# A change to a kernel

A Trainium2 kernel in raw Bass. Each change is traced through the code before it is run; then its result is given, and at the end why.

## The inputs

The reference program's inputs, by name, type and shape:

~~~text
L0_attn_x: float32 [2, 2048, 128]
L0_attn_time_mix_k: float32 [128]
L0_attn_time_mix_v: float32 [128]
L0_attn_time_mix_r: float32 [128]
L0_attn_time_decay: float32 [128]
L0_attn_time_first: float32 [128]
L0_attn_Wk: float32 [128, 128]
L0_attn_Wv: float32 [128, 128]
L0_attn_Wr: float32 [128, 128]
L0_attn_Wo: float32 [128, 128]
L0_attn_ln_w: float32 [128]
L0_attn_ln_b: float32 [128]
L0_ffn_slot_init: float32 [64, 128]
L0_ffn_w1: float32 [256, 64]
L0_ffn_b1: float32 [64]
L0_ffn_w2: float32 [64, 64]
L0_ffn_b2: float32 [64]
L0_ffn_tau: float32 [1]
L0_ffn_Wih: float32 [384, 128]
L0_ffn_Whh: float32 [384, 128]
L0_ffn_bih: float32 [384]
L0_ffn_bhh: float32 [384]
L0_ffn_wq: float32 [128, 32]
L0_ffn_bq: float32 [32]
L0_ffn_wk: float32 [128, 32]
L0_ffn_bk: float32 [32]
L0_ffn_wv: float32 [128, 128]
L0_ffn_bv: float32 [128]
L0_ffn_ln_g: float32 [128]
L0_ffn_ln_b: float32 [128]
L0_ffn_wvp: float32 [128, 128]
L0_ffn_bvp: float32 [128]
L0_ffn_wo: float32 [128, 128]
L0_ffn_bo: float32 [128]
L1_attn_w_rms_mix: float32 [128]
L1_attn_Wg: float32 [128, 128]
L1_attn_bg: float32 [128]
L1_attn_Wv: float32 [128, 128]
L1_attn_bv: float32 [128]
L1_attn_Wd: float32 [128, 128]
L1_attn_bd: float32 [128]
L1_attn_w_rms_attn: float32 [128]
L1_attn_Wqkv: float32 [384, 128]
L1_attn_Wo: float32 [128, 128]
L1_attn_w_rms_ffn: float32 [128]
L1_attn_Wgate: float32 [512, 128]
L1_attn_Wup: float32 [512, 128]
L1_attn_Wout: float32 [128, 512]
L1_ffn_router_ln_scale: float32 [128]
L1_ffn_router_ln_bias: float32 [128]
L1_ffn_router_w: float32 [8, 128]
L1_ffn_router_b: float32 [8]
L1_ffn_expert_ln_scale: float32 [8, 128]
L1_ffn_expert_ln_bias: float32 [8, 128]
L1_ffn_w1: float32 [8, 512, 128]
L1_ffn_b1: float32 [8, 512]
L1_ffn_w2: float32 [8, 128, 512]
L1_ffn_b2: float32 [8, 128]
~~~

## The kernel

This version passes the check below. Parts that the changes do not touch are left out, as marked.

~~~python
from contextlib import ExitStack
import concourse.bass as bass
from concourse import mybir
P = 128
F32 = mybir.dt.float32
BF16 = mybir.dt.bfloat16
U32 = mybir.dt.uint32
I32 = mybir.dt.int32
ALU = mybir.AluOpType
ACT = mybir.ActivationFunctionType
AX_X = mybir.AxisListType.X
B, T, C = 2, 2048, 128
NTOK = B * T
NT = NTOK // P
TG = 4
GW = TG * P
NG = NT // TG
QT = NT // 4
GB = NG // B
SLOTS = 64
NH, DH, DHP = 16, 8, 9
# ... lines 22 to 24 left out
DFF, NF = 512, 4
E = 8
TOP = 2
BT = 2
BW = BT * P
NBLK = TOP * NTOK // BW + E
XTILES = BT * (NBLK + 1)
XW = C + 2
PAD_ID = TOP * NTOK
NEG = -1.0e30
ROOTS = ([("x", 0), ("x", 1), ("xn", 0), ("x", 2), ("xn", 1), ("x", 3), ("xn", 2), ("xn", 3), ("slots", 0)]
         + [("x1", 0), ("x1", 1), ("x1n", 0), ("x1", 2), ("x1n", 1), ("x1", 3), ("x1n", 2), ("x1n", 3)]
         + [("x2", q) for q in range(4)] + [("x3", q) for q in range(4)])
LN_EPS, RMS_EPS, MOE_EPS = 1e-5, 1e-6, 1e-6
HQ = 4
NQ = NH // HQ
R3 = 3
# ... lines 42 to 47 left out
COLS = [("mk", 1), ("mv", 1), ("mr", 1), ("decay", 1), ("first", 1), ("ln_w", 1), ("ln_b", 1), ("bvp", 1),
# ... lines 49 to 52 left out
def root_no(of, q):
    return ROOTS.index((of, q)) + 1
def quarter(q):
    return slice(q * QT, (q + 1) * QT)
# ... lines 57 to 62 left out
def build(nc, x, mat0, mat1, mat2, cols, rows, w2s, bqk, b1s, moe_w1, moe_w2, moe_b2, ids, out):
# ... lines 64 to 70 left out
    q_dram = nc.dram_tensor("q_parts", [3, NH, DH, NTOK], BF16, kind="Internal").ap()
    k_dram = nc.dram_tensor("k_parts", [3, NH, DH, NTOK], BF16, kind="Internal").ap()
    xs_dram = nc.dram_tensor("x_sorted", [XTILES * P, XW], F32, kind="Internal").ap()
    y_dram = nc.dram_tensor("y_by_choice", [PAD_ID + NTOK + XTILES * P, C], F32, kind="Internal").ap()
    with ExitStack() as ctx:
        def sb(name, shape, dt=F32):
            return ctx.enter_context(nc.sbuf_tensor(name, shape, dt))
        def sem(name):
            return ctx.enter_context(nc.semaphore(name))
        M0, M1, M2 = sb("M0", [P, n0]), sb("M1", [P, n1]), sb("M2", [P, n2])
        CO, RO = sb("CO", [P, ncol]), sb("RO", [P, nrow])
        W2S, BQK, B1S = sb("W2S", [64, 64]), sb("BQK", [32, 2]), sb("B1S", [64, 1])
        B2E = sb("B2E", [E, P])
        ACC = sb("ACC", [P, NT, C])
        XN = sb("XN", [P, NT, C + 1])
        BIG = sb("BIG", [P, 4 * NTOK])
        SM = sb("SM", [P, 4096])
        m0 = {k: M0[:, a:b] for k, (a, b) in p0.items()}
        m1 = {k: M1[:, a:b] for k, (a, b) in p1.items()}
        m2 = {k: M2[:, a:b] for k, (a, b) in p2.items()}
        co = {k: CO[:, a:b] for k, (a, b) in pc.items()}
# ... lines 92 to 97 left out
        VE2, RS2 = sb("VE2", [P, NT]), sb("RS2", [P, NT])
# ... lines 99 to 103 left out
        bank = [PS[:, i, :] for i in range(8)]
        bank4 = [b.rearrange("p (t c) -> p t c", t=TG) for b in bank]
# ... lines 106 to 124 left out
        ld_m0, ld_x, ld_m1, ld_m2 = sem("ld_m0"), [sem(f"ld_x{i}") for i in range(4)], sem("ld_m1"), sem("ld_m2")
        ld_small = sem("ld_small")
        ld_w1, ld_w2, x3_added = sem("ld_w1"), sem("ld_w2"), sem("x3_added")
        dve_step, act_step, pool_step = sem("dve_step"), sem("act_step"), sem("pool_step")
        nb_ready, xn_quarter, xn_added, dif_ready = sem("nb_ready"), sem("xn_quarter"), sem("xn_added"), sem("dif_ready")
        alpha_max, alpha_exp, alpha_ready = sem("alpha_max"), sem("alpha_exp"), sem("alpha_ready")
        var_ready, rstd_ready = sem("var_ready"), sem("rstd_ready")
# ... lines 132 to 137 left out
        pre_mm, col_ready = sem("pre_mm"), sem("col_ready")
# ... lines 139 to 169 left out
        XL = BIG[:, 0:NT * XW].rearrange("p (t c) -> p t c", t=NT)
        XLT = BIG[:, NT * XW:NT * XW + NTOK]
        o = NTOK + B * (T + 1) + 2 + NT * SLOTS
        XR = BIG[:, o:o + NT * P].rearrange("p (t c) -> p t c", t=NT)
# ... lines 174 to 181 left out
        alphaT_ready, alphaTs_ready, o_ready, x1_ready = sem("alphaT_ready"), sem("alphaTs_ready"), sem("o_ready"), sem("x1_ready")
        xr2_ready, tr_ready, trs_ready = sem("xr2_ready"), sem("tr_ready"), sem("trs_ready")
# ... lines 184 to 188 left out
        part = [[SM[:, 1024 + 768 * i + 256 * j:1280 + 768 * i + 256 * j].bitcast(BF16) for j in range(3)] for i in range(2)]
        part2 = [[R2[:, 768 * i + 256 * j:768 * i + 256 * j + 256].bitcast(BF16) for j in range(3)] for i in range(2)]
# ... lines 191 to 194 left out
        x3_ready, x3T_ready, x3Ts_ready = sem("x3_ready"), sem("x3T_ready"), sem("x3Ts_ready")
        qkv_ready, q_split, k_split, v_copied = sem("qkv_ready"), sem("q_split"), sem("k_split"), sem("v_copied")
        q_out, k_out = [sem("q_out0"), sem("q_out1")], [sem("k_out0"), sem("k_out1")]
        o = NT * XW
# ... lines 199 to 203 left out
        assert o <= 4 * NTOK
        FN = 11
        SM2 = sb("SM2", [P, (2 + 3 * R3 - 8) * 512])
# ... lines 207 to 213 stand in the diff
        aoT = [R2[:, 1280 + P * i:1280 + P * i + P] for i in range(2)]
        ot_copied, o_turned, zero_bank = sem("ot_copied"), sem("o_turned"), sem("zero_bank")
        NGT_t = sb("NGT", [P, HQ * P])
        NGT = NGT_t[:, :].rearrange("p (h k) -> p h k", h=HQ)
        PSQ = [PS[:, 2 * r:2 * r + 2, :].rearrange("p b (h k) -> p (b h) k", h=2) for r in range(2)]
        zero_col = cst[:, 4:5]
# ... lines 220 to 225 left out
        vd_ready, ao_ready, aoT_ready, aoTs_ready, at_ready, x3_done = sem("vd_ready"), sem("ao_ready"), sem("aoT_ready"), sem("aoTs_ready"), sem("at_ready"), sem("x3_done")
        XF = BIG[:, NTOK:2 * NTOK].rearrange("p (t c) -> p t c", t=NT)
# ... lines 228 to 234 left out
        MW1 = BIG[:, 0:NTOK].rearrange("p (e h) -> p e h", e=E)
        MW2 = BIG[:, 3 * NTOK:4 * NTOK].rearrange("p (e f d) -> p e f d", e=E, f=NF)
        o = 2 * NTOK
        HE = BIG[:, o:o + NF * BW].rearrange("p (f t) -> p f t", f=NF)
        o += NF * BW
        XTS = BIG[:, o:o + BW]
        o += BW
        XI = BIG[:, o:o + BT * XW].rearrange("p (t c) -> p t c", t=BT)
        o += BT * XW
        YB = [BIG[:, o + P * i:o + P * i + P] for i in range(BT)]
# ... lines 245 to 251 stand in the diff
        LE = sb("LE", [P, NT, E])
        OH = [sb("OH0", [P, NT, E]), sb("OH1", [P, NT, E])]
        CUM = sb("CUM", [P, E, NT])
        POS = sb("POS", [P, NT, E])
        ONE = sb("ONE", [P, NT])
        CMP = sb("CMP", [P, E, NTOK // BW])
        NBL, BI, BS = sb("NBL", [P, E]), sb("BI", [P, E]), sb("BS", [P, E])
        BII = sb("BII", [P, E], I32)
        PJ, PJI = sb("PJ", [P, NT, TOP]), sb("PJI", [P, NT, TOP], I32)
        G12 = sb("G12", [P, TOP, NT])
        FT = SM2[:, 0:FN * XW].rearrange("p (t c) -> p t c", t=FN)
# ... lines 263 to 269 stand in the diff
        BLR = sb("BLR", [P, E])
        gTt = [SM[0:E, 512 * i:512 * i + 512] for i in range(2)]
        b1_mm, b1_done, w1_scaled = sem("b1_mm"), sem("b1_done"), sem("w1_scaled")
        gt_ready, gT_ready, gTs_ready, gb_ready, gb_used = sem("gt_ready"), sem("gT_ready"), sem("gTs_ready"), sem("gb_ready"), sem("gb_used")
        up_ready, act_ready, dn_ready, dn_used = sem("up_ready"), sem("act_ready"), sem("dn_ready"), sem("dn_used")
        st_out = sem("st_out")
# ... lines 276 to 281 stand in the diff
        def _(sp):
            def load_x(q):
                sp.dma_start(ACC[:, quarter(q), :], x_v[:, quarter(q), :]).then_inc(ld_x[q], 16)
            load_x(0)
            load_x(1)
            sp.dma_start(M0[:, :], mat0).then_inc(ld_m0, 16)
            for dst, src in ((CO, cols), (W2S, w2s), (BQK, bqk), (B1S, b1s), (B2E, moe_b2)):
                sp.dma_start(dst[:, :], src).then_inc(ld_small, 16)
            sp.dma_start(RO[:, :], rows.partition_broadcast(P)).then_inc(ld_small, 16)
            sp.dma_start(IDS[:, :], ids).then_inc(ld_small, 16)
            load_x(2)
            load_x(3)
            sp.dma_start(M1[:, :], mat1).then_inc(ld_m1, 16)
            sp.dma_start(M2[:, :], mat2).then_inc(ld_m2, 16)
            for n, t in enumerate(range(0, XTILES, FN)):
# ... lines 297 to 313 stand in the diff
                    sp.wait_ge(q_out[i // 2 % 2], 48 * (i // 4 + 1))
                    sp.wait_ge(k_out[i // 2 % 2], 48 * (i // 4 + 1))
                first = i % (NT // 2 // B) == 0
                for p in range(NPART):
                    sp.dma_start(QS[i % 2][8 * p:8 * p + 8, :, :],
                                 q_dram[QP[p]].rearrange("h d t -> d h t")[:, :, i * CW:(i + 1) * CW]).then_inc(q_in[i % 2], 16)
# ... lines 320 to 325 stand in the diff
            sp.wait_ge(ends_ready, 1)
            blocks = sp.value_load(BII[0:1, E - 1:E], min_val=E, max_val=NBLK)
            def block_rows(k):
                return xs_dram[bass.ts(k, BW), :].rearrange("(t p) c -> p t c", p=P)
            sp.dma_start(XI, block_rows(0)).then_inc(xi_ready, 16)
            with sp.Fori(0, blocks) as k:
                sp.wait_ge(xi_used, k + 1)
# ... lines 333 to 339 stand in the diff
                        sp.wait_ge(out_ready, g - 3)
                    for j in range(TOP):
                        src = y_dram[j * NTOK + g * GW:j * NTOK + (g + 1) * GW, :].rearrange("(t p) c -> p t c", p=P)
                        sp.dma_start(YR[g % 4][j], src).then_inc(y_in[g % 4], 16)
                if g >= 1:
                    sp.wait_ge(out_ready, g)
                    sp.dma_start(out_v[:, (g - 1) * TG:g * TG, :], ACC[:, (g - 1) * TG:g * TG, :]).then_inc(st_out, 16)
            sp.wait_ge(st_out, 16 * NG)
        @block.gpsimd
        def _(pool):
            nc.gpsimd.memset(MH[:, :], -0.5).then_inc(pool_step, 1)
            pool.wait_ge(pool_step, 1)
            def root(of, q):
                sl = slice(0, 1) if of == "slots" else quarter(q)
                pool.wait_ge(var_ready, root_no(of, q))
                if of == "x1n":
                    nc.gpsimd.tensor_tensor(RS2[:, sl], VE2[:, sl], MH[:, sl], ALU.pow)
                nc.gpsimd.tensor_tensor(RS[:, sl], VE[:, sl], MH[:, sl], ALU.pow).then_inc(rstd_ready, 1)
            nc.gpsimd.memset(XT[:, :, 0:1], 0.0).then_inc(fills, 1)
            nc.gpsimd.memset(XN[:, :, C:C + 1], 1.0).then_inc(fills, 1)
# ... lines 360 to 369 stand in the diff
            pool.wait_ge(ld_small, 16 * 7)
            pool.wait_ge(pool_step, 3)
            def difference(i):
                b, o = i // GB, (i % GB) * GW
# ... lines 374 to 376 left out
                nc.gpsimd.tensor_tensor(dif[i % 2], XT[:, b, o + 1:o + 1 + GW], XT[:, b, o:o + GW],
                                        ALU.subtract).then_inc(dif_ready, 1)
            def fill(n):
                t = n * FN
                w = min(FN, XTILES - t)
                if n >= 1:
                    pool.wait_ge(ft_out, 16 * n)
                nc.gpsimd.tensor_copy(FT[:, 0:w, C:C + 1], IDS[:, t:t + w].unsqueeze(2)).then_inc(ft_ready, 1)
            NFILL = (XTILES + FN - 1) // FN
# ... lines 386 to 395 stand in the diff
            for t in range(NT):
                for j in range(TOP):
                    pool.indirect_dma_start(xs_dram, bass.IndirectOffsetOnAxis(ap=PJI[:, t, j:j + 1], axis=0),
                                            XL[:, t, :], None).then_inc(xs_ready, 16)
# ... lines 400 to 405 stand in the diff
                    root("x3", q)
                pool.wait_ge(pts_ready, i + 1)
                if i >= R3:
                    pool.wait_ge(pv_ready, i - R3 + 1)
                nc.gpsimd.tensor_tensor(PC4[i % R3], PT4[i % R3], m2["maskcur"].unsqueeze(1).broadcast_to([P, HQ, P]),
                                        ALU.mult).then_inc(pc_ready, 1)
            root("x3", 3)
            for g in range(NG):
                sl = slice(g * TG, (g + 1) * TG)
# ... lines 415 to 427 stand in the diff
            def transposes(dst, src4, n=P):
                for t in range(TG):
                    last = tr(dst[0:n, t * P:(t + 1) * P], src4[:, t, 0:n], ident)
                return last
            pe.wait_ge(ld_m0, 16)
            pe.wait_ge(col_ready, 2)
            mm(bank[2][0:64, 0:1], m0["w1b"], col_t[:, 3:4], start=True, stop=True).then_inc(pre_mm, 1)
            for g in range(NG + 2):
                if g < NG:
# ... lines 437 to 442 left out
                    transposes(bank[1], XN[:, g * TG:(g + 1) * TG, :]).then_inc(xnT_ready, 1)
                if 1 <= g <= NG:
# ... lines 445 to 450 left out
                    mm(bank[2][0:64, :], m0["w1a"], xnT[i % 2], start=True, stop=True).then_inc(h1_ready, 1)
                if g >= 2:
                    i = g - 2
                    pe.wait_ge(h_ready, i + 1)
                    if i == 0:
                        pe.wait_ge(col_ready, 3)
# ... lines 457 to 533 left out
            for g in range(NG):
                if g >= 2:
                    pe.wait_ge(x1_ready, g - 1)
# ... lines 537 to 539 left out
                last.then_inc(o_ready, 1)
            pe.wait_ge(ld_m2, 16)
            pe.wait_ge(x1_ready, NG)
            mm(bank[1][:, 0:E], co["rln_b"].broadcast_to([P, P]), m2["router"], start=True, stop=True)
            pe.wait_ge(col_ready, 4)
            for g in range(NG + 1):
                if g < NG:
# ... lines 547 to 549 left out
                    transposes(bank[7], XL[:, g * TG:(g + 1) * TG, :]).then_inc(xlT_ready, 1)
# ... lines 551 to 555 left out
            def row_counts():
# ... lines 557 to 559 left out
                mm(bank[0][:, 0:NT * E], m2["ones"], M2d, start=True, stop=True).then_inc(count_mm, 1)
# ... lines 561 to 566 left out
            def gates_bias(i):
# ... lines 568 to 570 left out
                if i >= 2:
                    pe.wait_ge(gb_used, i - 1)
                for t in range(TG):
                    last = mm(bank4[i % 2][:, t, :], gTt[i % 2][:, t * P:(t + 1) * P], B2E[:, :], start=True, stop=True)
# ... lines 575 to 581 stand in the diff
                if 1 <= g <= NG:
                    i = g - 1
                    pe.wait_ge(trs_ready, i + 1)
                    if i >= 1:
                        pe.wait_ge(gate_ready, i)
                    for j, w in enumerate(("Wg", "Wv", "Wd")):
                        last = mm(bank[3 + j], m2[w], xrT[i % 2], start=True, stop=True)
# ... lines 589 to 604 left out
            for g in range(NG + 1):
                if g < NG:
# ... lines 607 to 609 left out
                    transposes(bank[0], XR[:, g * TG:(g + 1) * TG, :]).then_inc(x3T_ready, 1)
                if g >= 1:
                    i = g - 1
                    pe.wait_ge(x3Ts_ready, i + 1)
                    if i >= 2:
                        pe.wait_ge(q_split, i - 1)
                        pe.wait_ge(k_split, i - 1)
# ... lines 617 to 625 left out
            def scores(i):
# ... lines 627 to 634 left out
                first = c % (NT // B) == 0
# ... lines 636 to 649 left out
            def weighted(i):
                c, hq = i // NQ, i % NQ
                first = c % (NT // B) == 0
# ... lines 653 to 657 left out
                for h in range(HQ):
# ... lines 659 to 662 left out
                    else:
                        mm(dst, VN[:, c - 1, hh, :], PT4[i % R3][:, h, :], start=True, stop=False)
                        last = mm(dst, VD[:, c % 2, hh, :], PC4[i % R3][:, h, :], start=False, stop=True)
# ... lines 666 to 672 left out
                last.then_inc(o_turned, 1)
            def heads_turn(c):
                pe.wait_ge(ao_ready, c + 1)
# ... lines 676 to 687 stand in the diff
                    scores(i)
                if 2 <= i <= N + 1:
                    weights_turn(i - 2)
# ... lines 691 to 707 left out
            for g in range(NG + 2):
# ... lines 709 to 716 left out
                if g >= 2:
                    i = g - 2
                    pe.wait_ge(gu_used, NF * (i + 1))
# ... lines 720 to 753 left out
        def _(act):
            A = nc.scalar.activation
# ... lines 756 to 766 left out
            for g in range(NG + 1):
# ... lines 768 to 775 left out
                if g >= 1:
# ... lines 777 to 782 left out
                    A(hT[i % 2], bank[2][0:64, :], ACT.Gelu, bias=B1S[:, :]).then_inc(h_ready, 1)
                if g + 2 < NG:
                    second_norm(g + 2)
                if g >= 1:
# ... lines 787 to 790 left out
                    A(rT[i % 2], bank[6], ACT.Tanh, scale=0.5).then_inc(r_ready, 1)
            for b in range(B):
                act.wait_ge(alpha_max, b + 1)
                A(LG[:, batch(b), :], LG[:, batch(b), :], ACT.Exp).then_inc(alpha_exp, 1)
            def alpha_copy(g):
                act.wait_ge(alphaT_ready, g + 1)
                nc.scalar.copy(AT[:, g * GW:(g + 1) * GW], bank[1][0:64, :]).then_inc(alphaTs_ready, 1)
# ... lines 798 to 801 left out
            A(rz_t, rz_t, ACT.Tanh, scale=0.5).then_inc(slot_act, 1)
            alpha_copy(1)
            act.wait_ge(slot_dve, 4)
            A(n_t, n_t, ACT.Tanh).then_inc(slot_act, 1)
# ... lines 806 to 811 left out
            A(pe_t, sc_t, ACT.Exp, bias=cst[:, 2:3], accum_out=cst[:, 3:4]).then_inc(slot_act, 1)
# ... lines 813 to 815 left out
            alpha_copy(6)
            act.wait_ge(slot_pe, 9)
            nc.scalar.copy(yT_t, bank[4][:, 0:P]).then_inc(slot_act, 1)
# ... lines 819 to 833 stand in the diff
                    nc.scalar.copy(XLT[:, i * GW:(i + 1) * GW], bank[7]).then_inc(xlTs_ready, 1)
            act.wait_ge(gates_ready, 1)
            A(LE[:, :, :], LE[:, :, :], ACT.Exp).then_inc(gates_ready, 1)
            for g in range(NG + 1):
                if g < NG:
# ... lines 839 to 841 left out
                    A(xrT[g % 2], bank[2], ACT.Identity, bias=zero_col, scale=co["w_mix"]).then_inc(trs_ready, 1)
                if g >= 1:
# ... lines 844 to 849 left out
                    A(ta_t[i % 2], bank[5], ACT.Tanh, scale=0.5, bias=cst[:, 1:2]).then_inc(gate_ready, 1)
# ... lines 851 to 854 left out
            def scale_x2(g):
                if g * TG % QT == 0:
                    act.wait_ge(rstd_ready, root_no("x2", g * TG // QT))
# ... lines 858 to 861 left out
            for g in range(NG + 1):
                if g + 1 < NG:
                    scale_x2(g + 1)
                if g < NG:
                    act.wait_ge(x3T_ready, g + 1)
                    if g >= 2:
                        act.wait_ge(qkv_ready, g - 1)
                    A(x3T[g % 2], bank[0], ACT.Identity, bias=zero_col, scale=co["w_attn"]).then_inc(x3Ts_ready, 1)
                if g >= 1:
# ... lines 871 to 873 left out
                    if i >= 2:
                        act.wait_ge(q_out[i % 2], 48 * (i // 2))
                        act.wait_ge(k_out[i % 2], 48 * (i // 2))
                    A(part[i % 2][0], bank[o], ACT.Copy, scale=DH ** -0.5).then_inc(q_hi, 1)
                    nc.scalar.copy(part2[i % 2][0], bank[o + 1]).then_inc(k_hi, 1)
                    nc.scalar.copy(VN[:, i * TG:(i + 1) * TG, :, 0:DH],
                                   bank[o + 2].rearrange("p (t h d) -> p t h d", t=TG, h=NH)).then_inc(v_copied, 1)
            def exps(i):
                act.wait_ge(d_ready, i + 1)
                if i >= R3:
                    act.wait_ge(pt_ready, i - R3 + 1)
                for h in range(HQ):
                    last = A(P4[i % R3][:, h, :], PSQ[i % 2][:, h, P:2 * P], ACT.Exp, bias=NM[:, i % 2, h:h + 1])
                last.then_inc(p_ready, 1)
            def turned(i):
                act.wait_ge(pt_ready, i + 1)
                if i >= R3:
# ... lines 891 to 903 stand in the diff
                if ends_chunk(i - LAG_HEADS - 1):
                    c = (i - LAG_HEADS - 1) // NQ
                    act.wait_ge(aoT_ready, c + 1)
                    if c >= 2:
                        act.wait_ge(at_ready, c - 1)
                    nc.scalar.copy(aoT[c % 2], bank[7][:, 0:P]).then_inc(aoTs_ready, 1)
# ... lines 910 to 914 left out
            act.wait_ge(xs_ready, 16 * NT * TOP)
            def scale_x3(g):
                if g * TG % QT == 0:
                    act.wait_ge(rstd_ready, root_no("x3", g * TG // QT))
# ... lines 919 to 922 left out
            for g in range(NG + 1):
                if g + 1 < NG:
                    scale_x3(g + 1)
                if g < NG:
                    act.wait_ge(xfT_ready, g + 1)
                    if g >= 2:
                        act.wait_ge(gu_ready, NF * (g - 1))
                    A(xfT[g % 2], bank[0], ACT.Identity, bias=zero_col, scale=co["w_ffn"]).then_inc(xfTs_ready, 1)
                if g >= 1:
                    for f in range(NF):
# ... lines 933 to 936 left out
                        A(th_t[n % 2], bank[1 + 2 * (n % 2)], ACT.Tanh, scale=0.5).then_inc(th_ready, 1)
            act.wait_ge(ff_ready, NG)
            act.sem_inc(act_ready, 1)
            ends = [0] + [act.value_load(BII[0:1, e:e + 1], min_val=e + 1, max_val=NBLK) for e in range(E)]
            for e in range(E):
                with act.Fori(ends[e], ends[e + 1]) as k:
                    act.wait_ge(dn_ready, k * BT + 1)
                    for f in range(NF):
                        act.wait_ge(up_ready, k * NF + (f + 1))
                        A(HE[:, f, :], bank[f][:, 0:BW], ACT.Gelu, bias=B1C[:, e * NF + f:e * NF + f + 1]).then_inc(act_ready, 1)
        @block.vector
        def _(dve):
            V = nc.vector
            st = Steps(dve, dve_step)
            def statistics(of, q, src, eps, eps2=None):
                sl = slice(0, 1) if of == "slots" else quarter(q)
                if of == "x":
                    dve.wait_ge(ld_x[q], 16)
                for t in range(sl.start, sl.stop):
                    st(V.bn_stats(ST[:, t, :], src[:, t, 0:C]))
                st.wait()
                for t in range(sl.start, sl.stop):
                    st(V.bn_aggr(MV[:, t, :], ST[:, t, :]))
                st.wait()
                root_input(of, q, sl, eps, eps2)
            def root_input(of, q, sl, eps, eps2=None):
                n = root_no(of, q)
                before = [i + 1 for i, (_, p) in enumerate(ROOTS[:n - 1]) if p == q]
                if before:
                    dve.wait_ge(rstd_ready, before[-1])
# ... lines 967 to 977 left out
                if eps is not None:
                    last = V.tensor_scalar(VE[:, sl], v, eps, None, ALU.add)
                last.then_inc(var_ready, 1)
            def first_norm(of, q, src):
                dve.wait_ge(rstd_ready, root_no(of, q))
                for t in range(q * QT, (q + 1) * QT):
                    last = normalise(XN, src, t)
                    if t < (q + 1) * QT - 1:
                        st(last)
                last.then_inc(xn_quarter, 1)
                dve.wait_ge(xn_quarter, q + 1 + (4 if of == "x1" else 0))
            def minus_mean(of, q):
                dve.wait_ge(rstd_ready, root_no(of, q))
# ... lines 991 to 999 stand in the diff
                    first_norm(first, q, src)
                    statistics(second, q, XN, LN_EPS if eps2 is None else MOE_EPS, eps2)
# ... lines 1002 to 1007 stand in the diff
                return V.tensor_scalar(dst[:, t, 0:C], src[:, t, 0:C], MV[:, t, 0:1], RS[:, t:t + 1], ALU.subtract, ALU.mult)
            def constants():
                dve.wait_ge(ld_small, 16 * 7)
                dve.wait_ge(act_pre, 3)
                st(V.tensor_scalar(col_t[:, 0:1], col_t[:, 4:5], 0.5, 0.5, ALU.mult, ALU.add))
                st(V.tensor_scalar(cst[:, 0:1], co["bg"], 0.5, None, ALU.mult))
                st(V.tensor_scalar(cst[:, 1:2], co["bd"], 0.5, None, ALU.mult))
# ... lines 1015 to 1021 left out
                V.tensor_scalar(col_t[:, 3:4], col_t[:, 5:6], 1.0 / SLOTS, None, ALU.mult).then_inc(col_ready, 2)
# ... lines 1023 to 1026 left out
                V.tensor_scalar(W2S[:, :], W2S[:, :], col_t[0:64, 7:8], None, ALU.mult).then_inc(col_ready, 1)
# ... lines 1028 to 1031 left out
            def alpha_start(b):
                st.wait()
                sl = batch(b)
# ... lines 1035 to 1038 left out
            for g in range(NG + 3):
# ... lines 1040 to 1052 left out
                if 2 <= g <= NG + 1:
# ... lines 1054 to 1071 left out
                    sl = slice(i * TG, (i + 1) * TG)
# ... lines 1073 to 1080 left out
                if g >= 3:
# ... lines 1082 to 1084 left out
                    sl = slice(i * TG, (i + 1) * TG)
# ... lines 1086 to 1091 left out
            for b in range(B):
                sl = batch(b)
# ... lines 1094 to 1153 left out
            yy3 = yy_t.unsqueeze(1)
            statistics("slots", 0, yy3, LN_EPS)
            dve.wait_ge(rstd_ready, root_no("slots", 0))
            st(V.tensor_scalar(yy_t, yy_t, MV[:, 0, 0:1], RS[:, 0:1], ALU.subtract, ALU.mult))
            st.wait()
            st(V.tensor_tensor(yy_t, yy_t, ro["ln_g"], ALU.mult))
            st.wait()
            V.tensor_tensor(yy_t, yy_t, ro["ln_b"], ALU.add).then_inc(slot_dve, 1)
# ... lines 1162 to 1176 stand in the diff
            st(V.tensor_tensor(LE[:, :, :], bank[0][:, 0:NT * E].rearrange("p (t e) -> p t e", t=NT),
                               BLT[:, :].unsqueeze(1).broadcast_to([P, NT, E]), ALU.add))
            st.wait()
            for t in range(NT):
# ... lines 1181 to 1185 left out
            V.tensor_tensor(LE[:, :, :], LE[:, :, :], V8[:, :, 0:1].broadcast_to([P, NT, E]),
# ... lines 1187 to 1215 left out
            before = bank[1][:, 0:NT * E].rearrange("p (t e) -> p t e", t=NT)
# ... lines 1217 to 1244 left out
            for g in range(NG + 2):
# ... lines 1246 to 1257 left out
                if 1 <= g <= NG:
                    i = g - 1
                    sl = slice(i * TG, (i + 1) * TG)
# ... lines 1261 to 1266 left out
                if g >= 2:
                    i = g - 2
                    sl = slice(i * TG, (i + 1) * TG)
# ... lines 1270 to 1273 left out
            for g in range(NG):
                o = 1 + 3 * (g % 2)
                for (hi, src, scale, parts, r, split) in ((q_hi, bank[o], DH ** -0.5, part[g % 2], rest[0], q_split),
                                                          (k_hi, bank[o + 1], 1.0, part2[g % 2], rest[1], k_split)):
                    dve.wait_ge(hi, g + 1)
                    if g >= 1:
                        dve.wait_ge(split, g)
# ... lines 1281 to 1284 left out
                    V.tensor_tensor(parts[2], r, parts[1], ALU.subtract).then_inc(split, 1)
            dve.wait_ge(v_copied, NG)
            dve.wait_ge(q_split, NG)
            dve.wait_ge(k_split, NG)
            V.memset(cst[:, 9:10], 0.0).then_inc(phase_done, 1)
            maskp = m2["maskprev"].bitcast(U32).unsqueeze(1).broadcast_to([P, HQ, P])
            def softmax_input(i):
                c, r = i // NQ, i % 2
                first = c % (NT // B) == 0
# ... lines 1294 to 1305 left out
            def heads_out(c):
# ... lines 1307 to 1312 left out
                st(V.reciprocal(RC[:, :], o3[:, :, DH]))
                st.wait()
                V.tensor_tensor(AO[c % 2].rearrange("p (h d) -> p h d", h=NH), o3[:, :, 0:DH],
# ... lines 1316 to 1322 stand in the diff
                st(V.bn_stats(ST[:, c, :], XN[:, c, 0:C]))
                st.wait()
                st(V.bn_aggr(MV[:, c, :], ST[:, c, :]))
                if c % QT == QT - 1:
                    st.wait()
                    q = c // QT
                    root_input("x3", q, quarter(q), None, RMS_EPS)
# ... lines 1330 to 1343 left out
            def ff_add(i):
                sl = slice(i * TG, (i + 1) * TG)
# ... lines 1346 to 1349 left out
            for g in range(NG + 1):
                if g < NG:
                    for f in range(NF):
# ... lines 1353 to 1361 left out
                        V.tensor_tensor(hf_t[g % 2][:, f * GW:(f + 1) * GW], t1_t[n % 2], bank[2 + 2 * (n % 2)],
                                        ALU.mult).then_inc(gu_used, 1)
                if g >= 1:
                    ff_add(g - 1)
                if g < E:
                    V.tensor_scalar(MW1[:, g, :], MW1[:, g, :], co["els"][:, g:g + 1], None, ALU.mult).then_inc(w1_scaled, 1)
# ... lines 1368 to 1389 stand in the diff
                dve.wait_ge(y_in[g % 4], 16 * TOP * (g // 4 + 1))
                for j in range(TOP):
                    for t in range(TG):
                        n = g * TG + t
                        last = V.scalar_tensor_tensor(out=ACC[:, n, :], in0=YR[g % 4][j][:, t, :], scalar=G12[:, j, n:n + 1],
                                                      in1=ACC[:, n, :], op0=ALU.mult, op1=ALU.add)
# ... lines 1396 to 1400 left out
def kernel(**inp):
# ... lines 1402 to 1414 left out
    mat0 = pack(MAT0, {"Wk": arr(a + "Wk").T, "Wv": arr(a + "Wv").T, "Wr": arr(a + "Wr").T, "Wo": arr(a + "Wo").T,
                       "w1a": w1[:C], "w1b": w1[C:], "slotT": slot.T, "slotT2": np.tile(slot.T, (1, B)),
# ... lines 1417 to 1425 left out
    cols = pack(COLS, {"mk": arr(a + "time_mix_k")[:, None], "mv": arr(a + "time_mix_v")[:, None],
# ... lines 1427 to 1455 left out
~~~

## The check

Each version is built for the chip and then run in the instruction-level simulator with its race detector on. The run must end, and the outputs must be finite and agree with the reference within bounds. A version can fail by a data race, a semaphore race, a deadlock, NaN or inf, wrong values, a read of memory that it has not written, or a refusal by the build. The simulator fills memory that was never written with NaN and refuses most reads of bytes that still belong to an earlier tile.

## Change 1, to the kernel above

~~~diff
--- before.py
+++ after.py
@@ -207,7 +207,7 @@
         assert FN * XW <= (2 + 3 * R3 - 8) * 512
         tiles4 = [a[:, 512 * i:512 * i + 512].rearrange("p (h k) -> p h k", h=HQ)
                   for a, n in ((SM, 8), (SM2, 3 * R3 - 6)) for i in range(n)]
-        D4, P4, PT4, PC4 = tiles4[0:2], tiles4[2:2 + R3], tiles4[2 + R3:2 + 2 * R3], tiles4[2 + 2 * R3:2 + 3 * R3]
+        P4, PT4, PC4 = [tiles4[0], tiles4[1], tiles4[7]], [tiles4[5], tiles4[6], tiles4[8]], tiles4[2:5]
         ROT = 2 * NQ
         OT = [R2[:, P * i:P * i + P] for i in range(ROT)]
         AO = [R2[:, 1024 + P * i:1024 + P * i + P] for i in range(2)]
@@ -245,7 +245,8 @@
         YR = [[BIG[:, NTOK + 1024 * i + 512 * j:NTOK + 1024 * i + 512 * j + 512].rearrange("p (t c) -> p t c", t=TG)
                for j in range(TOP)] for i in range(4)]
         IDT = sb("IDT", [P, BT, 2])
-        DST = sb("DST", [P, BT])
+        IDN = sb("IDN", [P, BT, 2])
+        DST = sb("DST", [P, BT, 2])
         DSTI = sb("DSTI", [P, BT], I32)
         IDS = sb("IDS", [P, XTILES])
         GT = sb("GT", [P, NT, E])
@@ -263,7 +264,7 @@
         ft_ready, ft_out, count_mm, pos_ready, xs_ready = sem("ft_ready"), sem("ft_out"), sem("count_mm"), sem("pos_ready"), sem("xs_ready")
         m_ready, ends_ready = sem("m_ready"), sem("ends_ready")
         xi_ready, xi_used, x_turned, xT_ready = sem("xi_ready"), sem("xi_used"), sem("x_turned"), sem("xT_ready")
-        idx_ready, y_copied, y_sent, y_in = sem("idx_ready"), sem("y_copied"), sem("y_sent"), [sem(f"y_in{i}") for i in range(4)]
+        idx_ready, y_copied, y_sent, y_in = sem("idx_ready"), sem("y_copied"), [sem(f"y_sent{t}") for t in range(BT)], [sem(f"y_in{i}") for i in range(4)]
         out_ready = sem("out_ready")
         y_seen, loads_seen = sem("y_seen"), sem("loads_seen")
         B1C = sb("B1C", [P, E * NF])
@@ -276,6 +277,8 @@
         N = NT * NQ
         LAG_SUMS, LAG_HEADS, LAG_PROJ, LAG = 6, 7, 8, 11
         assert E * NF == NT
+        def bias_columns(c):
+            return range(2 * c - NT, 2 * c - NT + 2) if c >= NT // 2 else ()
         def ends_chunk(i):
             return 0 <= i < N and i % NQ == NQ - 1
         @block.sync
@@ -297,17 +300,7 @@
                 w = min(FN, XTILES - t)
                 sp.wait_ge(ft_ready, n + 1)
                 sp.dma_start(xs_dram[t * P:(t + w) * P, :].rearrange("(t p) c -> p t c", p=P), FT[:, 0:w, :]).then_inc(ft_out, 16)
-            for g in range(NG):
-                for (split, parts, dram, went) in ((q_split, part, q_dram, q_out), (k_split, part2, k_dram, k_out)):
-                    sp.wait_ge(split, g + 1)
-                    for j in range(3):
-                        sp.dma_start(dram[j].rearrange("h d t -> (h d) t")[:, g * GW:(g + 1) * GW],
-                                     parts[g % 2][j]).then_inc(went[g % 2], 16)
-            sp.wait_ge(x3T_ready, NG)
-            for i in range(NT // 2):
-                if i == 1:
-                    sp.wait_ge(xs_ready, 16 * NT * TOP)
-                    sp.dma_start(MW1, moe_w1).then_inc(ld_w1, 16)
+            def load_pair(i):
                 if i >= 2:
                     sp.wait_ge(s_ready, 2 * NQ * (i - 1))
                 if i % 2 == 0:
@@ -320,6 +313,23 @@
                     lo = P if first else 0
                     sp.dma_start(KS[i % 2][8 * p:8 * p + 8, :, lo:3 * P],
                                  k_dram[KP[p]].rearrange("h d t -> d h t")[:, :, i * CW - P + lo:(i + 1) * CW]).then_inc(k_in[i % 2], 16)
+            for g in range(NG):
+                if g == NG - 2:
+                    sp.wait_ge(x3T_ready, NG // 2)
+                    load_pair(0)
+                if g == NG - 1:
+                    sp.wait_ge(x3T_ready, NG)
+                    load_pair(1)
+                for (split, parts, dram, went) in ((q_split, part, q_dram, q_out), (k_split, part2, k_dram, k_out)):
+                    sp.wait_ge(split, g + 1)
+                    for j in range(3):
+                        sp.dma_start(dram[j].rearrange("h d t -> (h d) t")[:, g * GW:(g + 1) * GW],
+                                     parts[g % 2][j]).then_inc(went[g % 2], 16)
+            for i in range(2, NT // 2):
+                if i == 4:
+                    sp.wait_ge(xs_ready, 16 * NT * TOP)
+                    sp.dma_start(MW1, moe_w1).then_inc(ld_w1, 16)
+                load_pair(i)
             meet(sp, 5)
             sp.dma_start(MW2, moe_w2).then_inc(ld_w2, 16)
             sp.wait_ge(ff_ready, NG - 1)
@@ -333,7 +343,9 @@
                 sp.dma_start(XI, block_rows(k + 1)).then_inc(xi_ready, 16)
             sp.wait_ge(xi_ready, blocks * 16 + 16)
             sp.sem_inc(loads_seen, 1)
-            sp.wait_ge(y_sent, blocks * (16 * BT) + 16)
+            for t in range(BT):
+                sp.wait_ge(y_sent[t], blocks * 16 + 16)
+                sp.sem_inc(loads_seen, 1)
             for g in range(NG + 1):
                 if g < NG:
                     if g >= 4:
@@ -360,10 +372,6 @@
             nc.gpsimd.memset(VN[:, :, :, DH:DHP], 1.0).then_inc(fills, 1)
             for of, q in ROOTS[:8]:
                 root(of, q)
-            for q in range(4):
-                pool.wait_ge(xn_quarter, q + 1)
-                nc.gpsimd.tensor_tensor(ACC[:, quarter(q), :], ACC[:, quarter(q), :], XN[:, quarter(q), 0:C],
-                                        ALU.add).then_inc(xn_added, 1)
             nc.gpsimd.memset(FT[:, :, :], 0.0).then_inc(pool_step, 1)
             pool.wait_ge(pool_step, 2)
             nc.gpsimd.memset(FT[:, :, C + 1:C + 2], -1.0).then_inc(pool_step, 1)
@@ -386,10 +394,19 @@
             for n in range(max(NFILL, NG)):
                 if n < NG:
                     difference(n)
+                if 1 <= n <= 4:
+                    q = n - 1
+                    pool.wait_ge(xn_quarter, n)
+                    nc.gpsimd.tensor_tensor(ACC[:, quarter(q), :], ACC[:, quarter(q), :], XN[:, quarter(q), 0:C],
+                                            ALU.add).then_inc(xn_added, 1)
                 if n < NFILL:
                     fill(n)
             for of, q in ROOTS[8:17]:
                 root(of, q)
+            pool.wait_ge(rstd_ready, root_no("x1n", 3))
+            for q in range(4):
+                nc.gpsimd.tensor_tensor(XR[:, quarter(q), :], XN[:, quarter(q), 0:C],
+                                        RS2[:, quarter(q)].unsqueeze(2).broadcast_to([P, QT, C]), ALU.mult).then_inc(xr2_ready, 1)
             pool.wait_ge(ft_out, 16 * NFILL)
             pool.wait_ge(pos_ready, 1)
             X2_ROOTS = (6, 11, 17, 23)
@@ -400,6 +417,8 @@
                 if t in X2_ROOTS:
                     root("x2", X2_ROOTS.index(t))
             meet(pool, 4)
+            for r in range(2):
+                pool.wait_ge(q_out[r], 48 * NG // 2)
             for i in range(NT * NQ):
                 if i >= QT * NQ + LAG and (i - LAG) % (QT * NQ) == 0:
                     q = (i - LAG) // (QT * NQ) - 1
@@ -415,13 +434,14 @@
                 nc.gpsimd.tensor_tensor(ACC[:, sl, :], ACC[:, sl, :], XN[:, sl, 0:C], ALU.add).then_inc(x3_added, 1)
             pool.wait_ge(ends_ready, 1)
             blocks = pool.value_load(BII[0:1, E - 1:E], min_val=E, max_val=NBLK)
-            pool.dma_start(y_dram[PAD_ID + NTOK + XTILES * P - 1:, 0:NT], ONE[0:1, :]).then_inc(y_sent, 16)
+            for t in range(BT):
+                pool.dma_start(y_dram[PAD_ID + NTOK + XTILES * P - 1 - t, 0:NT].unsqueeze(0), ONE[0:1, :]).then_inc(y_sent[t], 16)
             with pool.Fori(0, blocks) as k:
                 for t in range(BT):
                     pool.wait_ge(y_copied, k * BT + (t + 2))
                     pool.sem_inc(y_seen, 1)
                     pool.indirect_dma_start(y_dram, bass.IndirectOffsetOnAxis(ap=DSTI[:, t:t + 1], axis=0),
-                                            YB[t], None).then_inc(y_sent, 16)
+                                            YB[t], None).then_inc(y_sent[t], 16)
         @block.tensor
         def _(pe):
             mm, tr = nc.tensor.matmul, nc.tensor.transpose
@@ -575,7 +595,7 @@
                 last.then_inc(gb_ready, 1)
             for g in range(NG + 2):
                 if g < NG:
-                    pe.wait_ge(xr2_ready, g + 1)
+                    pe.wait_ge(xr2_ready, g * TG // QT + 1)
                     if g >= 1:
                         pe.wait_ge(trs_ready, g)
                     transposes(bank[2], XR[:, g * TG:(g + 1) * TG, :]).then_inc(tr_ready, 1)
@@ -676,12 +696,14 @@
                 tr(bank[7][:, 0:P], AO[c % 2], ident).then_inc(aoT_ready, 1)
             def out_proj(c):
                 pe.wait_ge(aoTs_ready, c + 1)
-                mm(bank[7][:, 0:P], aoT[c % 2], m2["Wo"], start=True, stop=True)
-                if c == 0:
+                last = mm(bank[7][:, 0:P], aoT[c % 2], m2["Wo"], start=True, stop=True)
+                if c == NT // 2:
                     pe.wait_ge(ld_w1, 16)
-                e, f = c // NF, c % NF
-                mm(bank[7][:, P:P + 1], MW1[:, e, f * P:(f + 1) * P], co["elb"][:, e:e + 1],
-                   start=True, stop=True).then_inc(at_ready, 1)
+                for j, n in enumerate(bias_columns(c)):
+                    e, f = n // NF, n % NF
+                    last = mm(bank[7][:, P + j:P + j + 1], MW1[:, e, f * P:(f + 1) * P], co["elb"][:, e:e + 1],
+                              start=True, stop=True)
+                last.then_inc(at_ready, 1)
             pe.wait_ge(zero_bank, 1)
             for i in range(N + LAG):
                 if i < N:
@@ -819,15 +841,13 @@
             alpha_copy(7)
             act.wait_ge(slot_pe, 10)
             A(svT_t, bank[5][:, 0:P], ACT.Identity, bias=co["bvp"]).then_inc(slot_act, 1)
+            act.wait_ge(o_ready, NG)
             for g in range(NG + 1):
                 if g < NG:
                     act.wait_ge(nb_ready, 4 + g * TG // QT + 1)
                     for t in range(g * TG, (g + 1) * TG):
                         last = A(XL[:, t, 0:C], XN[:, t, 0:C], ACT.Identity, bias=NB[:, t:t + 1], scale=RS[:, t:t + 1])
                     last.then_inc(xl_ready, 1)
-                    for t in range(g * TG, (g + 1) * TG):
-                        last = A(XR[:, t, :], XN[:, t, 0:C], ACT.Identity, bias=zero_col, scale=RS2[:, t:t + 1])
-                    last.then_inc(xr2_ready, 1)
                 if g >= 1:
                     i = g - 1
                     act.wait_ge(xlT_ready, i + 1)
@@ -891,13 +911,13 @@
                     act.wait_ge(pv_ready, i - R3 + 1)
                     act.wait_ge(pc_ready, i - R3 + 1)
                 nc.scalar.copy(PT4[i % R3], bank4[4 + i % 2]).then_inc(pts_ready, 1)
-            for r in range(2):
-                act.wait_ge(q_out[r], 48 * NG // 2)
-                act.wait_ge(k_out[r], 48 * NG // 2)
             for i in range(N + LAG):
                 if 5 <= i <= N + 4:
                     j = i - 5
                     act.wait_ge(pv_ready, j + 1)
+                    if j == 0:
+                        for r in range(2):
+                            act.wait_ge(k_out[r], 48 * NG // 2)
                     if j >= ROT:
                         act.wait_ge(o_turned, (j - ROT) // NQ + 1)
                     nc.scalar.copy(OT[j % ROT], bank[6][:, 0:P]).then_inc(ot_copied, 1)
@@ -991,9 +1011,10 @@
                 sl = quarter(q)
                 V.scalar_tensor_tensor(out=NB[:, sl], in0=MV[:, sl, 0], scalar=-1.0, in1=RS[:, sl],
                                        op0=ALU.mult, op1=ALU.mult).then_inc(nb_ready, 1)
-            def two_norms(first, second, src, eps2, between=None):
-                statistics(first, 0, src, LN_EPS)
-                statistics(first, 1, src, LN_EPS)
+            def two_norms(first, second, src, eps2, between=None, before=lambda q: None):
+                for q in range(2):
+                    before(q)
+                    statistics(first, q, src, LN_EPS)
                 if between:
                     between()
                 for q in range(4):
@@ -1002,6 +1023,7 @@
                     if q >= 1:
                         minus_mean(second, q - 1)
                     if q + 2 < 4:
+                        before(q + 2)
                         statistics(first, q + 2, src, LN_EPS)
                 minus_mean(second, 3)
             def normalise(dst, src, t):
@@ -1162,15 +1184,17 @@
             dve.wait_ge(slot_pe, 11)
             V.tensor_tensor(SVO[:, :, :], bank[0][0:64, 0:B * P].rearrange("p (b c) -> p b c", b=B),
                             ro["bo"][0:64, :].unsqueeze(1).broadcast_to([64, B, P]), ALU.add).then_inc(phase_done, 1)
-            for g in range(NG):
-                sl = slice(g * TG, (g + 1) * TG)
-                dve.wait_ge(o_ready, g + 1)
-                V.tensor_tensor(ACC[:, sl, :], ACC[:, sl, :], bank4[1 + g % 2], ALU.add).then_inc(x1_ready, 1)
-            dve.wait_ge(ld_m2, 16)
-            V.tensor_scalar(BLR[:, :], m2["router"], co["rln_s"], None, ALU.mult).then_inc(col_ready, 1)
-            dve.wait_ge(x1_ready, NG)
-            st(V.tensor_scalar(XL[:, :, C:C + 1], IDS[:, 0:NT].unsqueeze(2), float(-PAD_ID), None, ALU.add))
-            two_norms("x1", "x1n", ACC, RMS_EPS)
+            def x1_quarter(q):
+                for g in range(q * QT // TG, (q + 1) * QT // TG):
+                    sl = slice(g * TG, (g + 1) * TG)
+                    dve.wait_ge(o_ready, g + 1)
+                    V.tensor_tensor(ACC[:, sl, :], ACC[:, sl, :], bank4[1 + g % 2], ALU.add).then_inc(x1_ready, 1)
+                dve.wait_ge(x1_ready, (q + 1) * QT // TG)
+                if q == 3:
+                    dve.wait_ge(ld_m2, 16)
+                    V.tensor_scalar(BLR[:, :], m2["router"], co["rln_s"], None, ALU.mult).then_inc(col_ready, 1)
+                    st(V.tensor_scalar(XL[:, :, C:C + 1], IDS[:, 0:NT].unsqueeze(2), float(-PAD_ID), None, ALU.add))
+            two_norms("x1", "x1n", ACC, RMS_EPS, before=x1_quarter)
             dve.wait_ge(rl_ready, 1)
             st(V.tensor_tensor(BLT[:, :], bank[1][:, 0:E], ro["router_b"], ALU.add))
             st.wait()
@@ -1316,7 +1340,10 @@
                                 RC[:, :].unsqueeze(2).broadcast_to([P, NH, DH]), ALU.mult).then_inc(ao_ready, 1)
             def residual(c):
                 dve.wait_ge(at_ready, c + 1)
-                st(V.tensor_tensor(B1C[:, c:c + 1], bank[7][:, P:P + 1], co["b1"][:, c:c + 1], ALU.add))
+                cols = bias_columns(c)
+                if cols:
+                    a, b = cols[0], cols[-1] + 1
+                    st(V.tensor_tensor(B1C[:, a:b], bank[7][:, P:P + b - a], co["b1"][:, a:b], ALU.add))
                 V.tensor_tensor(XN[:, c, 0:C], XN[:, c, 0:C], bank[7][:, 0:P], ALU.add).then_inc(x3_done, 1)
             def x3_statistics(c):
                 dve.wait_ge(x3_done, c + 1)
@@ -1368,22 +1395,26 @@
             dve.wait_ge(ff_used, NG)
             ends = [0] + [dve.value_load(BII[0:1, e:e + 1], min_val=e + 1, max_val=NBLK) for e in range(E)]
             dve.sem_inc(y_copied, 1)
+            dve.sem_inc(idx_ready, 1)
             dve.wait_ge(x_turned, 1)
             V.tensor_copy(XTS, bank[4][:, 0:BW]).then_inc(xT_ready, 1)
             V.tensor_copy(IDT[:, :, :], XI[:, :, C:XW]).then_inc(xi_used, 1)
             for e in range(E):
                 with dve.Fori(ends[e], ends[e + 1]) as k:
                     dve.wait_ge(x_turned, k + 2)
+                    dve.wait_ge(idx_ready, k * (3 + BT) + 1)
+                    V.tensor_copy(IDN[:, :, :], XI[:, :, C:XW]).then_inc(xi_used, 1)
+                    dve.wait_ge(xi_used, k + 2)
                     dve.wait_ge(up_ready, k * NF + NF)
                     V.tensor_copy(XTS, bank[4][:, 0:BW]).then_inc(xT_ready, 1)
-                    dve.wait_ge(y_sent, k * (16 * BT) + 16)
-                    dve.wait_ge(xi_used, k + 1)
-                    V.tensor_scalar(DST[:, :], IDT[:, :, 1], float(e), float(NTOK), ALU.not_equal, ALU.mult).then_inc(idx_ready, 1)
-                    dve.wait_ge(idx_ready, k * 2 + 1)
-                    V.tensor_tensor(DSTI[:, :], DST[:, :], IDT[:, :, 0], ALU.add).then_inc(idx_ready, 1)
-                    dve.wait_ge(idx_ready, k * 2 + 2)
-                    V.tensor_copy(IDT[:, :, :], XI[:, :, C:XW]).then_inc(xi_used, 1)
+                    V.tensor_scalar(DST[:, :, 0], IDT[:, :, 1], float(e), float(NTOK), ALU.not_equal, ALU.mult).then_inc(idx_ready, 1)
+                    dve.wait_ge(idx_ready, k * (3 + BT) + 2)
+                    V.tensor_tensor(DST[:, :, 1], DST[:, :, 0], IDT[:, :, 0], ALU.add).then_inc(idx_ready, 1)
+                    dve.wait_ge(idx_ready, k * (3 + BT) + 3)
+                    V.tensor_copy(IDT[:, :, :], IDN[:, :, :]).then_inc(idx_ready, 1)
                     for t in range(BT):
+                        dve.wait_ge(y_sent[t], k * 16 + 16)
+                        V.tensor_copy(DSTI[:, t:t + 1], DST[:, t:t + 1, 1]).then_inc(idx_ready, 1)
                         dve.wait_ge(dn_ready, k * BT + (t + 2))
                         V.tensor_copy(YB[t], bank[5 + t][:, 0:P]).then_inc(y_copied, 1)
             for g in range(NG):
~~~

### Trace

1. The hunks in order.
- tiles4: D4 is dropped. P4 = tiles 0, 1, 7; PT4 = 5, 6, 8; PC4 = 2, 3, 4.
- IDN is added, and DST becomes [P, BT, 2].
- y_sent becomes one semaphore per t.
- bias_columns is new.
- SP: load_pair(0) and load_pair(1) move into the split-store loop, and MW1 loads at i == 4.
- SP: the tail waits on y_sent[t].
- Pool: the ACC += XN adds move into the fill loop.
- Pool: XR is now written by Pool per quarter (xr2_ready).
- Pool: q_out waits are added, and there are two initial y_dram writes.
- PE: the xr2_ready index and out_proj bias columns in bank 7 change.
- ACT: an o_ready wait is added, the XR writes are removed, and the q_out/k_out waits move.
- DVE: two_norms takes `before`, x1_quarter is new, residual takes two columns, and the expert loop changes.

2. Tiles. SM holds eight 512-word tiles and SM2 three, so indices 0 to 10 exist. `part` covers SM 1024 to 2559, exactly tiles 2, 3 and 4, now PC4. Can Pool overwrite parts still being stored? Pool waits `q_out[r], 48 * NG // 2` = 192, and each r receives four groups of 48. That closes it. P4 no longer touches `part`, so ACT may start exps without q_out. Printed exps reads PSQ, not D4; no printed line names D4.

3. PT4[2] = tile 8 = SM2 words 0 to 511, which FT also uses. FT is read by the ft_out DMAs. What orders ACT behind them? Pool waits `ft_out, 16 * NFILL`, then runs root("x2", ...), and ACT's scale_x2 waits rstd_ready for x2. That chain precedes every turned(i).

4. part2 lies in R2 0 to 1535, under OT, AO and aoT. ACT's first OT write, at j == 0, now waits k_out[0] and k_out[1] >= 192. AO follows o_turned and aoT follows AO, so both inherit the order.

5. SP loads. With NG = 8, load_pair(0) comes at g = 6 after x3T_ready >= 4 and q_out[0], k_out[0] >= 48. Could 48 be a mixture of groups 0 and 2? ACT waits q_out[0] and k_out[0] >= 48 before writing part[0] for group 2, so group 2's stores start only after group 0's landed. Pair 0 covers tokens 0 to 255 and pair 1 tokens 256 to 511, both in group 0. Pair 2 waits q_out[1] >= 48 (group 1), and its keys start at 384. Pair 12 waits 192 on q_out[0].

6. Destination of the early loads. XR occupies BIG words 10244 to 14339, and groups 0 to 3 end at 12291. The QS/KS definitions are left out. From NT*XW = 4160, two QS of 2048 words and two KS of 3072 would put KS[0] at 8256 to 11327, inside XR groups 0 to 2, and KS[1] beyond that. The waits 4 and NG agree with such a layout, but the printed lines do not prove it.

7. Deadlock at g = 7? SP waits x3T_ready 8 before storing group 7. PE's eighth transpose needs scale_x2(7), issued in ACT's iteration 6, and earlier qkv work. ACT's copy of group 6 needs q_out[0] >= 144, from groups 0, 2 and 4, already issued. PE needs splits only up to earlier groups. No cycle appears.

8. MW1 loads at i == 4 after xs_ready 1024. PE first needs it at c = 16, while pair 4 serves c = 8, so SP is ahead. bias_columns(16) is 0, 1 and bias_columns(31) is 30, 31: all 32 columns once. The two one-column matmuls each start and stop, so the second clearing has_written loses no data. DVE reads bank 7 columns 128 to 129 after at_ready, whose increment sits on the last matmul.

9. Pool adds. Quarter q waits xn_quarter q+1, with n = 1 to 4 inside max(NFILL, NG) = 8 trips, so all four run. Whether a left-out DVE or ACT wait on xn_added could hold back something difference(n) needs is not shown. A wait early in the recurrent phase would be the danger.

10. XR on Pool. `rstd_ready, root_no("x1n", 3)` is 17, the last of ROOTS[8:17]. RS2 and the XN quarters are written by then. The operands are SBUF fp32, legal for GpSimd. Each partition's RS2 is produced and consumed by the same Q7 core. PE waits 1, 1, 2, 2, 3, 3, 4, 4 for g = 0 to 7, and four increments occur. DVE's later overwrite of XN follows gates, which follow transposes of XR. A left-out waiter expecting xr2_ready above 4 cannot be excluded.

11. x1_quarter. q = 0 handles g = 0, 1 and q = 3 handles g = 6, 7. PE at g waits x1_ready g-1, so it never needs the norm of its own quarter first. The ROOTS order x1 0, x1 1, x1n 0, x1 2 is kept. ACT may now see nb_ready before the o matmuls end, and XL overlays older BIG contents; `act.wait_ge(o_ready, NG)` closes that. The XL id column is written in q == 3, after o_ready 8. col_ready reaches 4 there, as PE expects.

12. Expert loop. idx_ready starts at 1 and gains 3 + 2 = 5 per trip. k = 0: wait 1, DST[...,0] makes 2, wait 2, DST[...,1] makes 3, wait 3, IDT makes 4, DSTI makes 5 and 6. k = 1 waits 6, which matches. IDN reads XI after x_turned k+2, raises xi_used to k+2, and `dve.wait_ge(xi_used, k + 2)` precedes the IDT copy. SP's (k+1)-th refill waits k+2, so block k+1 is not overwritten before IDN took it. At the last k the same sums hold.

13. DSTI[t] is rewritten after y_sent[t] >= 16k+16, meaning the initial write plus k scatters. Only one DMA per semaphore is in flight. Pool's scatter waits y_copied, incremented by the YB copy issued after the DSTI copy on the same engine. Does that cover DSTI? The wait is on a later DVE instruction; VectorE's queue is strict FIFO and the Trainium skill's PSUM page ties engine updates to completion. The kernel's loops with one increment on `last` use the same reliance, which is support rather than proof.

14. Initial y_dram writes. They hit the last two rows, in the prefetch-only block NBLK, which no scatter names if pad ids follow slots. The shape is [1, 32] on both sides. SP waits each y_sent[t] to blocks*16+16. loads_seen rises to 3, and no printed line waits on it. The tensors' own bytes grow by 24 a partition.

15. Weighing. No printed line yields a fault. The riskiest new access is KS[0] loading over XR, closed by `sp.wait_ge(x3T_ready, NG // 2)` if the layout is as computed. Next come the moved adds and the DSTI order. The forecast is a pass; the residual risk is mainly a race.

Verdict before the run: it passes the check (chance of passing: 77 in 100).

### Result

The version passed the check.

## Why change 1 passed

A near version failed with a data race:

~~~text
RaceCondition: Single-core race (core 0)
READ(RS2) without proper synchronization with prior op WRITE(RS2) which is Pool instruction #49, but this READ is only synchronized with Pool instructions through #48.
Prior Instruction I-540 :  PL TensorTensor wait:S[var_ready]>=16 out=[dt.float32@RS2_set+16:[[32, 128], [1, 8]]] in=[dt.float32@VE2_set+16:[[32, 128], [1, 8]], dt.float32@MH_set+16:[[32, 128], [1, 8]]] op=AluOpType.pow 
Current Instruction I-547 :  PL TensorTensor out=[dt.float32@BIG_set+12292:[[16384, 128], [1, 1024]]] in=[dt.float32@XN_set+2064:[[4128, 128], [129, 8], [1, 128]], dt.float32@RS2_set+16:[[32, 128], [1, 8], [0, 128]]] op=AluOpType.mult  update:S[xr2_ready]++1
~~~

From that version to this one:

~~~diff
--- before.py
+++ after.py
@@ -404,4 +404,5 @@
             for of, q in ROOTS[8:17]:
                 root(of, q)
+            pool.wait_ge(rstd_ready, root_no("x1n", 3))
             for q in range(4):
                 nc.gpsimd.tensor_tensor(XR[:, quarter(q), :], XN[:, quarter(q), 0:C],
~~~

Pool now builds XR. `root` raises RS2 with `pow` and attaches no increment; only the following RS `pow` carries `.then_inc(rstd_ready, 1)`. The multiply then reads `RS2[:, quarter(q)]` on the same engine, and ACT, which did this before, no longer stands between.

`pool.wait_ge(rstd_ready, root_no("x1n", 3))` keeps it right. "x1n" 3 is root 17, the last of `ROOTS[8:17]`, so the wait covers every RS and RS2 quarter.

The near version lacks only that line. I-540 waits `var_ready` >= 16, root "x1n" 2, and writes RS2+16. I-547 reads RS2+16 to +23 and writes XR at BIG+12292, quarter 2 (10244 + 2048). Pool was synchronised only through #48; the write is #49. Earlier results were likely covered indirectly: before root 17, DVE waits for root 15, the previous root of quarter 3, and raises `var_ready`, on which Pool waits. Nothing of that kind covers root 16.

The deciding rule comes from the message: the checker does not take Pool program order as completion. The Trainium skill's GPSIMD page states a narrower hazard, a read of partitions that a different core wrote. Here all operands start at partition 0, so each core reads its own partitions. Harm on a chip: not run.

The trace in hindsight. The forecast was right. Step 10 decided it: it names the wait, recounts root 17 and the `xr2_ready` values 1, 1, 2, 2, 3, 3, 4, 4. It gives no account of what Pool order alone would miss. Step 6 rested on a guessed QS/KS layout, and step 15 ranked that access first; the printed lines still do not prove it. Steps 9 and 10 left unseen waiters on `xn_added` and `xr2_ready` open, and step 13 the DSTI order; the pass settles these for the simulator only.

To carry over. When an elementwise step moves onto the GpSimd engine that produced its operand, look for a wait on a semaphore raised by the last producing instruction or by a later compute instruction of that engine, or for an explicit drain; this checker does not accept that engine's program order.
